# A change to a kernel

A Trainium2 kernel in raw Bass. Each change is traced through the code before it is run; then its result is given, and at the end why.

## The inputs

From the reference program:

~~~python
kernel_name = 'mk_gnn_resnorm_d2_gnn_r64_06a3cc'
~~~

The reference program's inputs, by name, type and shape:

~~~text
x: float32 [100000, 128]
src: int32 [25000]
dst: int32 [25000]
L0_gnn_W_msg: float32 [256, 128]
L0_gnn_b_msg: float32 [128]
L0_gnn_W_upd: float32 [256, 128]
L0_gnn_b_upd: float32 [128]
L1_gnn_W: float32 [128, 128]
L1_gnn_att_src: float32 [1, 4, 32]
L1_gnn_att_dst: float32 [1, 4, 32]
~~~

## The kernel

This version passes the check below. Parts that the changes do not touch are left out, as marked.

~~~python
from contextlib import ExitStack
import numpy as np
import concourse.bass as bass
from concourse import mybir
F32, BF16, F16, I32 = mybir.dt.float32, mybir.dt.bfloat16, mybir.dt.float16, mybir.dt.int32
ALU = mybir.AluOpType
ACT = mybir.ActivationFunctionType
AX = mybir.AxisListType
P = 128
EPS = 1e-5
ROOT_EPS = EPS ** 0.5
SLOPE = 0.2
BIG = 1e30
TINY = 1e-30
ROUND = 1.5 * 2.0 ** 30
NO_ROW = 1e6
LATE, LATE_COLS = 18, 196
SOFT_BACK1 = 2
SOFT_MAX = 10
SOFT_BACK2 = 15
SOFT_EXP = 18
# ... lines 22 to 28 stand in the diff
    E = src.shape[0]
    H, HD = att_src.shape[1], att_src.shape[2]
    T = -(-E // P)
    ST = 4
    NV = T // ST
    J = 4
    GROUP = P * J
# ... lines 36 to 42 stand in the diff
    D0 = C0 + NV + len(C_MORE)
    D_DENSE = NG - D0
    assert D_DENSE < NV
    assert D == P and T == NV * ST and N == FULL * GROUP + TAIL * J and NG == 4 * NV
    assert T * P - E < T and NV % 4 == 1
    NU = T // 2
    A_LOOK, A_NU = 8, 40
    EARLY = P - LATE
    LP = 126
# ... lines 52 to 61 left out
    with ExitStack() as ctx:
        def sb(name, shape, dt=F32):
            return ctx.enter_context(nc.sbuf_tensor(name, shape, dt))
        def sem(name):
            return ctx.enter_context(nc.semaphore(name))
        def sems(name, n):
            return [sem(f"{name}{k}") for k in range(n)]
        bank = ctx.enter_context(nc.psum_tensor("bank", [P, 8, 512], F32))
        rows = sb("rows", [P, T, D])
# ... lines 71 to 83 left out
        first_end = sb("first_end", [P, T])
# ... lines 85 to 88 left out
        first_w = sb("first_w", [P, H])
        first_bn = sb("first_bn", [P, 6])
        first_mv = sb("first_mv", [P, 6])
        deg = sb("deg", [P, T])
        src_half = sb("src_half", [P, T])
        count_t = sb("count_t", [P, T])
        look = sb("look", [P, 2, T + 1], F16)
        first_half = sb("first_half", [P, 1])
        ends = sb("ends", [P, 2])
# ... lines 98 to 103 stand in the diff
        keys16 = hA.rearrange("p h t -> p (h t)")[:, 0:T].bitcast(F16)
        diff16 = hA.rearrange("p h t -> p (h t)")[:, T:T + P // 2].bitcast(F16)
        src_b2 = hB.rearrange("p h t -> p (h t)")[:, 0:4 * P].rearrange("p (k c) -> p k c", k=2)
        ge = hB.rearrange("p h t -> p (h t)")[:, 4 * P:6 * P].bitcast(F16).rearrange("p (k c) -> p k c", k=2)
        carry4 = sb("carry4", [P, H])
        carry_row = sb("carry_row", [P, D])
        carry_deg = sb("carry_deg", [P, 1])
        carry_from = sb("carry_from", [P, P])
# ... lines 112 to 149 left out
        first_x1, first_h, first_sum, first_out = [y_e[:, 1, k * D:(k + 1) * D] for k in range(4)]
        first_self = x1_t[:, 0:D]
# ... lines 152 to 164 left out
        src_loaded, dst_loaded, w_loaded = sem("src_loaded"), sem("dst_loaded"), sem("w_loaded")
        att_loaded = sem("att_loaded")
        pool_const = sem("pool_const")
        keys_made, look_pe, look_ready, src_cols_saved = sem("keys_made"), sem("look_pe"), sem("look_ready"), sem("src_cols_saved")
        src_b_landed, ge_made, look_made, found = sems("src_b_landed", 4), sem("ge_made"), sem("look_made"), sem("found")
        code_made, q_made_rows = sem("code_made"), sem("q_made_rows")
        masks_made, masks_chain = sem("masks_made"), sem("masks_chain")
        setup_dve, setup_pe, weights_ready = sem("setup_dve"), sem("setup_pe"), sem("weights_ready")
        x_loaded, out_stored = sems("x_loaded", 4), sems("out_stored", 4)
        xt_made, xt_ready, yz_made = sem("xt_made"), sem("xt_ready"), sem("yz_made")
        stats_done, q_made, s_made, out_ready = sem("stats_done"), sem("q_made"), sem("s_made"), sem("out_ready")
        root_done, ms_made, root_o_done = sem("root_done"), sem("ms_made"), sem("root_o_done")
        src_landed, src_saved, scanned = sems("src_landed", 4), sems("src_saved", 2), sem("scanned")
        a1_made, at_ready, a2_made, ysrc_made = sem("a1_made"), sem("at_ready"), sem("a2_made"), sem("ysrc_made")
        carry_made, carry_ready, carry_done = sem("carry_made"), sem("carry_ready"), sem("carry_done")
        dst_landed = sems("dst_landed", 4)
        sums_made, e1_made, et_ready, e2_made = sem("sums_made"), sem("e1_made"), sem("et_ready"), sem("e2_made")
        delta_made, y_made, sq_done, r_made = sem("delta_made"), sem("y_made"), sem("sq_done"), sem("r_made")
        x1_made, e3_made, x1t_ready, e4_made = sem("x1_made"), sem("e3_made"), sem("x1t_ready"), sem("e4_made")
        a_kept = sem("a_kept")
        y_stored, node_stored = sems("y_stored", 2), sems("node_stored", 2)
        h_kept, h_stored = sem("h_kept"), sem("h_stored")
        late_idx_saved, late_idx_loaded = sem("late_idx_saved"), sem("late_idx_loaded")
        late_saved, late_loaded, late_scattered = sem("late_saved"), sem("late_loaded"), sem("late_scattered")
        due_made, h_loaded, first_h_landed, tail_carried = (sem("due_made"), sems("h_loaded", 4), sem("first_h_landed"),
                                                            sem("tail_carried"))
        ys_loaded, ds_landed = sems("ys_loaded", 4), sems("ds_landed", 4)
        sq2_done, c3_made, yt_ready, c4_made = sem("sq2_done"), sem("c3_made"), sem("yt_ready"), sem("c4_made")
        r2_made, h2_made = sem("r2_made"), sem("h2_made")
        alpha_made, soft_dve, soft_pe, soft_act = sem("alpha_made"), sem("soft_dve"), sem("soft_pe"), sem("soft_act")
        weighted, summed = sem("weighted"), sem("summed")
        sums_stored = sems("sums_stored", 4)
        first_x1_landed, first_sum_landed = sem("first_x1_landed"), sem("first_sum_landed")
        first_self_made, first_total, first_chain = sem("first_self_made"), sem("first_total"), sem("first_chain")
        first_root_done, first_fin, first_scattered = sem("first_root_done"), sem("first_fin"), sem("first_scattered")
        node_loaded = sems("node_loaded", 4)
# ... lines 201 to 206 stand in the diff
        def atleast(eng, s, value):
            if not isinstance(value, int) or value > 0:
                eng.wait_ge(s, value)
        def group(g):
            return g, g // 4, g % 4
        def over_steps(g0, step):
            for v in range(NV):
                step(v, v // 4, v % 4, group(g0 + v), v == 0)
        def b_groups(v):
            return [] if v in B_LESS else [group(B0 + v - sum(w < v for w in B_LESS))]
        def over_b_steps(step):
            for v in range(NV):
                step(v, v // 4, v % 4, b_groups(v), v == 0)
        def c_groups(v):
            g = C0 + v + sum(w < v for w in C_MORE)
            return [group(g + k) for k in range(2 if v in C_MORE else 1)]
# ... lines 223 to 228 stand in the diff
            return group(D0 + v - 1) if 0 < v <= D_DENSE else None
        def over_d_steps(step):
            for v in range(NV):
                step(v, v // 4, v % 4, d_group(v), d_prior(v))
        def batch(v):
            return v if v < 2 else 1 + v // 2
        def steps_of(b):
# ... lines 236 to 241 stand in the diff
            n, u, k = g
            return (n - 1, u - 1, 3) if k == 0 else (n - 1, u, k - 1)
        def parts_of(g):
            return TAIL if isinstance(g[0], int) and g[0] == NG - 1 else P
        def prior(g):
            return None if g[0] == 0 else before(g)
        def fills(v):
            return v // 2 + 1
# ... lines 250 to 252 left out
        def h_buf(v):
            return (node if v % 4 < 2 else e_t)[:, v % 2, :]
        def late_buf(k):
            return x_in[:, k, :] if k < 4 else out_st[:, k - 4, :]
        def step_cols(table, v):
            return table[:, bass.ds(v * ST * D, ST * D)]
# ... lines 259 to 261 left out
        def _(sp):
# ... lines 263 to 267 left out
            sp.dma_start(b_rows, b_upd.rearrange("(a d) -> a d", a=1).to_broadcast([P, D])).then_inc(w_loaded, 16)
            sp.dma_start(bm_row, b_msg.rearrange("(a d) -> a d", a=1).to_broadcast([P, D])).then_inc(w_loaded, 16)
# ... lines 270 to 279 left out
            with nc.allow_non_contiguous_dma(reason="the first destination of each partition"):
                sp.dma_start(next_first[0:P - 1, :], dst[T:P * T - T + 1 + 0:T].rearrange("(p t) -> p t", t=1)
                             ).then_inc(dst_loaded, 16)
            def load_x(g):
# ... lines 284 to 290 left out
                else:
                    sp.dma_start(x_in[:, k, :], x_main[bass.ds(n, 1)].rearrange("a p f -> (a p) f")
                                 ).then_inc(x_loaded[k], 16)
            def store_out(g):
# ... lines 295 to 300 left out
                else:
                    sp.dma_start(out_main[bass.ds(n, 1)].rearrange("a p f -> (a p) f"), out_st[:, k, :]
# ... lines 303 to 313 left out
            def load_src(u):
                atleast(sp, ge_made, u - 3)
                if u == 0:
                    sp.wait_ge(src_cols_saved, 32)
                sp.dma_start(src_buf(u), src_cols[2 * u:2 * u + 2, :].rearrange("(a t) p -> a (t p)", a=1
                                                                                ).to_broadcast([P, 2 * P])
                             ).then_inc(src_b_landed[u % 4], 16)
            def step_a(v, i, s, g, first):
# ... lines 322 to 327 left out
                if 0 <= v - A_LOOK + 3 < A_NU:
                    load_src(v - A_LOOK + 3)
# ... lines 330 to 337 left out
            def store_node(v, i, s):
                sp.wait_ge(x1_made, v + 1)
                sp.dma_start(node_rows[:, bass.ds(v * ST * D, ST * D)], node[:, s % 2, :]).then_inc(node_stored[s % 2], 16)
            def store_y(v, s):
                sp.wait_ge(y_made, v + 1)
                sp.dma_start(y_rows[:, bass.ds(v * ST * D, ST * D)], y_e[:, s % 2, :]).then_inc(y_stored[s % 2], 16)
# ... lines 344 to 346 left out
            def step_b(v, i, s, gs, first):
                for g in gs:
# ... lines 349 to 351 left out
                if not first:
# ... lines 353 to 358 left out
            def load_ys(v):
                atleast(sp, c3_made, v - 3)
                atleast(sp, sq2_done, v - 3)
                sp.dma_start(ring[:, v % 4, :], src_rows[:, bass.ds(v * ST * D, ST * D)]).then_inc(ys_loaded[v % 4], 16)
            sp.wait_ge(src_saved[0], 16 * (NV // 2 + 1))
            sp.wait_ge(src_saved[1], 16 * (NV // 2))
            sp.wait_ge(e1_made, NV)
            for v in range(4):
                load_ys(v)
# ... lines 368 to 379 stand in the diff
                    dense(g)
            over_c_steps(step_c)
            sp.wait_ge(node_stored[0], 16 * (NV // 2 + 1))
            sp.wait_ge(node_stored[1], 16 * (NV // 2))
            sp.wait_ge(h_stored, 16 * NV)
            sp.wait_ge(c3_made, NV)
            sp.wait_ge(sq2_done, NV)
            sp.wait_ge(c4_made, NV)
            def load_d(v):
                atleast(sp, total_made, v - 3)
                sp.dma_start(ring[:, v % 4, :], step_cols(node_rows, v)).then_inc(node_loaded[v % 4], 16)
                atleast(sp, parts_made, v - 3)
                sp.dma_start(h_buf(v), step_cols(h_rows, v)).then_inc(h_loaded[v % 4], 16)
            def store_sums(v):
                sp.wait_ge(summed, v * ST + ST)
                sp.dma_start(step_cols(src_rows, v), rows[:, v * ST:(v + 1) * ST, :].rearrange("p a d -> p (a d)")
                             ).then_inc(sums_stored[v % 4], 16)
            def store_late(v):
                sp.wait_ge(fin_made, v + 1)
                sp.dma_start(step_cols(late_rows, v), rows[EARLY:P, v * ST:(v + 1) * ST, :].rearrange("p a d -> p (a d)")
# ... lines 400 to 428 left out
        def _(pool):
# ... lines 430 to 443 left out
            pool.affine_select(out=head_mask, in_=head_mask, compare_op=ALU.is_ge, fill=0.0, base=0,
                               pattern=[[-HD, H]], channel_multiplier=1).then_inc(pool_const, 1)
            pool.wait_ge(pool_const, 6)
            pool.affine_select(out=head_mask, in_=head_mask, compare_op=ALU.is_ge, fill=0.0, base=HD - 1,
                               pattern=[[HD, H]], channel_multiplier=-1).then_inc(pool_const, 1)
# ... lines 449 to 452 left out
            def gather(table, idx, t, dest, landed):
                pool.indirect_dma_start(dest, None, table, bass.IndirectOffsetOnAxis(ap=idx[:, t:t + 1], axis=0)
                                        ).then_inc(landed, 16)
            def tile_of(buf, k, j):
                return buf[:, k, j * D:(j + 1) * D]
# ... lines 458 to 478 left out
            for v in range(NV):
# ... lines 480 to 482 left out
                for j in range(ST):
                    t = v * ST + j
                    pool.indirect_dma_start(tile_of(ring, k, j), None, y_rows.rearrange("p (t d) -> (p t) d", d=D),
                                            bass.IndirectOffsetOnAxis(ap=q_i[:, t:t + 1], axis=0),
# ... lines 487 to 490 left out
            pool.wait_ge(ge_made, NU)
            for dest, table, landed in ((first_x1, node_rows, first_x1_landed), (first_h, h_rows, first_h_landed)):
                pool.indirect_dma_start(dest, None, table.rearrange("p (t d) -> (p t) d", d=D),
                                        bass.IndirectOffsetOnAxis(ap=first_at[:, :], axis=0)).then_inc(landed, 16)
# ... lines 495 to 499 left out
            for v in range(NV):
                if v == NV - 1:
                    for k in range(4):
                        pool.wait_ge(sums_stored[k], 16 * ((NV - 1 - k) // 4 + 1))
                    pool.indirect_dma_start(first_sum, None, src_rows.rearrange("p (t d) -> (p t) d", d=D),
                                            bass.IndirectOffsetOnAxis(ap=first_at[:, :], axis=0)
                                            ).then_inc(first_sum_landed, 16)
                pool.wait_ge(fin_made, v + 1)
                for j in range(ST):
                    t = v * ST + j
                    pool.indirect_dma_start(out[:, :], bass.IndirectOffsetOnAxis(ap=dst_inner[0:EARLY, t:t + 1], axis=0),
                                            rows[0:EARLY, t, :], None, bounds_check=last_node, oob_is_err=False
                                            ).then_inc(out_scattered, 16)
            pool.wait_ge(late_idx_loaded, 16)
            for k in range(LS):
                pool.wait_ge(late_loaded, 16 * LS)
                for i in range(4 * k, min(4 * k + 4, LT)):
                    pool.indirect_dma_start(out[:, :], bass.IndirectOffsetOnAxis(ap=late_i[0:LP, i:i + 1], axis=0),
# ... lines 518 to 520 left out
            pool.indirect_dma_start(out[:, :], bass.IndirectOffsetOnAxis(ap=first_write[:, :], axis=0), first_out, None,
# ... lines 522 to 526 left out
        def _(pe):
# ... lines 528 to 569 left out
            def transpose4(b, buf):
                for j in range(ST):
                    mm = pe.transpose(bank[:, b, j * P:(j + 1) * P], buf[:, j * D:(j + 1) * D], ident[:, :])
# ... lines 573 to 598 left out
            def look_bank(u):
                return (6 if u < A_NU else 4) + u % 2
            def look_up(u):
                pe.wait_ge(ge_made, u + 1)
                atleast(pe, found, u - 1)
                if u == 0:
                    pe.wait_ge(look_ready, 2)
                if u == A_NU:
                    pe.wait_ge(a_kept, NV)
                for a in range(2):
                    c = a * (T + 4)
                    pe.matmul(bank[:, look_bank(u), c:c + T + 1], ge[:, u % 2, a * P:(a + 1) * P], look[:, 0, :],
                              start=True, stop=False)
                    mm = pe.matmul(bank[:, look_bank(u), c:c + T + 1], ge[:, u % 2, a * P:(a + 1) * P], look[:, 1, :],
                                   start=False, stop=True)
                mm.then_inc(look_made, 1)
            def step_a(v, i, s, g, first):
# ... lines 616 to 620 left out
                if 0 <= v - A_LOOK < A_NU:
                    look_up(v - A_LOOK)
# ... lines 623 to 632 left out
            def e2(v, s):
                pe.wait_ge(et_ready, v + 1)
                atleast(pe, y_made, v)
                if v == 0:
                    pe.wait_ge(found, A_NU)
# ... lines 638 to 647 left out
                    pe.wait_ge(carry_done, 1)
                transpose4(4, node[:, k, :]).then_inc(e3_made, 1)
            def e4(v):
                pe.wait_ge(x1t_ready, v + 1)
                for j in range(ST):
                    mm = pe.matmul(bank[:, 4 + j // 2, (j % 2) * HB:(j % 2 + 1) * HB], x1_t[:, j * P:(j + 1) * P],
                                   w_ha[:, :], start=True, stop=True)
                mm.then_inc(e4_made, 1)
# ... lines 656 to 669 stand in the diff
            pe.wait_ge(carry_ready, 1)
# ... lines 671 to 676 stand in the diff
                pe.wait_ge(soft_dve, count)
                pe.matmul(region, lhsT, rhs, start=True, stop=True).then_inc(soft_pe, 1)
            def c3(v, k):
                pe.wait_ge(ds_landed[v % 4], 16 * ST * (v // 4 + 1))
                atleast(pe, yt_ready, v)
                transpose4(1, ring[:, v % 4, :]).then_inc(c3_made, 1)
            def c4(v, k):
                pe.wait_ge(yt_ready, v + 1)
                atleast(pe, h2_made, v)
                if v == 0:
                    pe.wait_ge(soft_dve, SOFT_BACK1 + 1)
                for j in range(ST):
                    mm = pe.matmul(bank[:, 6 + j // 2, (j % 2) * HA:(j % 2 + 1) * HA], e_t[:, k, j * P:(j + 1) * P],
                                   w_ha[:, 0:HA], start=True, stop=True)
                mm.then_inc(c4_made, 1)
            def step_c(v, i, s, gs, first):
                g = gs[0]
# ... lines 694 to 704 stand in the diff
                if first:
                    soft_matmul(SOFT_BACK1, back_from[:, :], hA[:, :, 0], bank[:, 6, 0:H])
                else:
                    c4(v - 1, (s + 1) % 2)
            over_c_steps(step_c)
            make_yz(LAST_C)
            c3(NV - 1, (NV - 1) % 2)
            c4(NV - 1, (NV - 1) % 2)
            pe.wait_ge(h2_made, NV)
            soft_matmul(SOFT_MAX, ones_f[:, :], rest, bank[:, 1, :])
            soft_matmul(SOFT_BACK2, back_from[:, :], hA[:, :, 0], bank[:, 4, 0:H])
            soft_matmul(SOFT_SUM, carry_from[:, :], hA[:, :, T - 1], bank[:, 5, 0:H])
            soft_matmul(SOFT_BACK3, back_from[:, :], hA[:, :, 0], bank[:, 6, 0:H])
# ... lines 718 to 721 left out
            def total_terms(v, s):
                pe.wait_ge(parts_made, v + 1)
                pe.matmul(bank[:, 4 + s, :], ident[:, :], self_term[:, v % 2, :], start=False, stop=False)
                pe.wait_ge(summed, v * ST + ST)
                pe.matmul(bank[:, 4 + s, :], ident[:, :], rows[:, v * ST:(v + 1) * ST, :].rearrange("p a d -> p (a d)"),
                          start=False, stop=True).then_inc(total_made, 1)
            def step_d(v, i, s, g, done):
# ... lines 729 to 732 left out
                if v == 0:
                    pe.wait_ge(soft_dve, SOFT_W)
# ... lines 735 to 737 left out
            pe.matmul(bank[:, 1, 0:D], carry_from[:, :], rows[:, T - 1, :], start=True, stop=False).then_inc(tail_carried, 1)
            pe.wait_ge(first_x1_landed, 16)
            pe.matmul(bank[:, 1, 0:D], ident[:, :], first_x1, start=False, stop=False)
            pe.wait_ge(first_self_made, 1)
            pe.matmul(bank[:, 1, 0:D], ident[:, :], first_self, start=False, stop=False)
# ... lines 743 to 745 left out
        def _(act):
            def mean_square(out1, in_, squares_to):
                return nc.scalar.activation(squares_to, in_, ACT.Square, scale=float(D) ** -0.5, accum_out=out1)
            def dense_stats(g):
                n, u, k = g
                parts = parts_of(g)
                for half in range(2):
                    act.wait_ge(yz_made, 2 * n + half + 1)
                    for j in range(2):
                        last = mean_square(q_z[0:parts, half, j:j + 1], bank[0:parts, YZ_BANK + half, j * 256:j * 256 + 256],
                                           squares[0:parts, half, j, :])
                    last.then_inc(stats_done, 1)
# ... lines 758 to 761 left out
            def keep_a1(v, k):
                act.wait_ge(a1_made, v + 1)
                atleast(act, a2_made, v - 1)
                nc.scalar.copy(e_t[:, k, :], bank[:, 1, :]).then_inc(at_ready, 1)
            def keep_ysrc(v, i, s):
                act.wait_ge(a2_made, v + 1)
                atleast(act, src_saved[s % 2], 16 * (fills(v) - 1))
                nc.scalar.copy(y_src[:, s % 2, :], bank[:, 4, :]).then_inc(ysrc_made, 1)
            def step_a(v, i, s, g, first):
# ... lines 771 to 777 left out
            def keep_e1(v, k):
# ... lines 779 to 782 left out
                nc.scalar.copy(e_t[:, k, :], bank[:, 1, :]).then_inc(et_ready, 1)
            def keep_e3(v):
                act.wait_ge(e3_made, v + 1)
                atleast(act, e4_made, v)
                nc.scalar.copy(x1_t[:, :], bank[:, 4, :]).then_inc(x1t_ready, 1)
            def edge_squares(v, rows_of, used, done):
                atleast(act, used, v)
                for j in range(ST):
                    last = mean_square(ms_e[:, j:j + 1], rows_of[:, j * D:(j + 1) * D], squares_e[:, j, :])
                last.then_inc(ms_made, 1)
                act.wait_ge(ms_made, v + 1 if done is sq_done else v + 1 + NV)
                nc.scalar.activation(root_e[:, :], ms_e[:, :], ACT.Sqrt, bias=eps_col[:, 1:2]).then_inc(done, 1)
            def keep_h(v):
# ... lines 796 to 799 left out
                nc.scalar.copy(h_st.rearrange("p (b j c) -> p b j c", b=2, j=2),
                               bank[:, 4:6, 0:2 * HB].rearrange("p b (j c) -> p b j c", c=HB)[:, :, :, 0:D]).then_inc(h_kept, 1)
            def step_b(v, i, s, gs, first):
                if v >= 2:
                    keep_h(v - 2)
                for g in gs:
                    dense_stats(prior(g))
                if not first:
# ... lines 808 to 817 left out
            def keep_c3(v, k):
                act.wait_ge(c3_made, v + 1)
                atleast(act, c4_made, v - 1)
                nc.scalar.copy(e_t[:, k, :], bank[:, 1, :]).then_inc(yt_ready, 1)
            def step_c(v, i, s, gs, first):
                if not first:
                    keep_c3(v - 1, (s + 1) % 2)
                for g in gs:
# ... lines 826 to 832 left out
            act.wait_ge(soft_dve, SOFT_EXP)
            nc.scalar.activation(hB[:, :, :], hB[:, :, :], ACT.Exp).then_inc(soft_act, 1)
            act.wait_ge(soft_dve, SOFT_EXP2)
            nc.scalar.activation(hC[:, :, :], hC[:, :, :], ACT.Exp).then_inc(soft_act, 1)
            nc.scalar.activation(eps_col[:, 3:4], eps_col[:, 0:1], ACT.Sqrt, bias=eps_col[:, 1:2])
            def keep_xt_d(g):
# ... lines 839 to 844 left out
                nc.scalar.copy(dst4, src4).then_inc(xt_ready, 1)
# ... lines 846 to 850 left out
            def finish(v):
                act.wait_ge(norm_ready, batch(v) + 1)
                act.wait_ge(sums_stored[v % 4], 16 * (v // 4 + 1))
                if v < NV - 1:
                    act.wait_ge(summed, v * ST + ST + 1)
                else:
                    act.wait_ge(tail_carried, 1)
                for j in range(ST):
                    last = nc.scalar.activation(rows[:, v * ST + j, :], bank[:, 4 + v % 4, j * D:(j + 1) * D], ACT.Identity,
                                                bias=shift[:, v % 2, j:j + 1], scale=rstd[:, v % 2, j:j + 1])
                last.then_inc(fin_made, 1)
            def step_d(v, i, s, g, done):
                if g is not None:
                    keep_xt_d(g)
                if v >= 5:
                    finish(v - 3)
                if done is not None:
                    dense_stats(done)
                if v in (1, 2):
                    finish(v - 1)
                if v < 2:
                    root(v)
                elif v >= 4 and v % 2 == 0:
                    root(batch(v - 1))
            act.wait_ge(c4_made, NV)
# ... lines 876 to 886 left out
        def _(dve):
            v_ = nc.vector
            chain = {"setup": 0, "masks": 0, "soft": 0, "first": 0}
# ... lines 890 to 897 left out
            def make_masks():
# ... lines 899 to 922 left out
                mask_step(v_.tensor_tensor(first_end[:, :], in_first[:, :], is_last[:, :], ALU.mult))
                mask_step(v_.tensor_reduce(first_n[:, 1:2], first_end[:, :], AX.X, ALU.add))
# ... lines 925 to 931 left out
            def make_weights():
# ... lines 933 to 973 left out
                for bias, blocks in ((bias_yz, (0, 1)), (bias_y, (0, 0)), (bias_c, (2, 2))):
                    for c, m in enumerate(blocks):
                        last = v_.tensor_copy(bias[:, :].rearrange("p (a c) -> p a c", a=2)[:, :, c * D:(c + 1) * D],
                                              acc_b[:, m * D:(m + 1) * D].rearrange("p (u d) -> p u d", u=1
                                                                                    ).to_broadcast([P, 2, D]))
                last.then_inc(weights_ready, 1)
# ... lines 980 to 990 left out
            def finish_half(g, half):
# ... lines 992 to 1000 left out
                s2 = s_z[0:parts, half, :].rearrange("p (j u) -> p j u", u=1).to_broadcast([parts, 2, D])
                o2 = out_st[0:parts, k, half * 2 * D:(half + 1) * 2 * D].rearrange("p (j d) -> p j d", j=2)
                v_.tensor_tensor(o2, z2, s2, ALU.mult).then_inc(out_ready, 1)
            def scan_tile(v, s, j):
                t = v * ST + j
                got = bank[:, 5, j * D:(j + 1) * D]
                if isinstance(t, int) and t == 0:
                    v_.tensor_copy(rows[:, 0, :], got).then_inc(scanned, 1)
                    return
                dve.wait_ge(scanned, t)
                v_.scalar_tensor_tensor(rows[:, bass.ds(t, 1), :].rearrange("p a d -> p (a d)"),
                                        rows[:, bass.ds(t - 1, 1), :].rearrange("p a d -> p (a d)"),
                                        same[:, bass.ds(t, 1)], got, ALU.mult, ALU.add).then_inc(scanned, 1)
# ... lines 1014 to 1032 left out
            def reached(u):
                dve.wait_ge(src_b_landed[u % 4], 16 * (u // 4 + 1))
                atleast(dve, look_made, u - 1)
                v_.tensor_scalar(ge[:, u % 2, :], src_buf(u), first_half[:, :], None, ALU.is_gt).then_inc(ge_made, 1)
            def find(u):
                b = (6 if u < A_NU else 4) + u % 2
                dve.wait_ge(look_made, u + 1)
                both = bank[:, b, 0:2 * (T + 4)].rearrange("p (a t) -> p a t", a=2)
                c = 2 * u % 16
                v_.tensor_copy(counted[:, c:c + 2].rearrange("p (a t) -> p a t", t=1), both[:, :, T:T + 1])
                for a in range(2):
                    t = 2 * u + a
                    last = v_.scalar_tensor_tensor(both[:, a, 0:T], both[:, a, 0:T], src_half[:, t:t + 1], count_t[:, :],
                                                   ALU.is_equal, ALU.mult, accum_out=place[:, c + a:c + a + 1])
                last.then_inc(found, 1)
            def name_rows(m):
                t0, t1 = 8 * m, min(8 * m + 8, T)
                w = t1 - t0
                c = t0 % 16
                dve.wait_ge(found, t1 // 2)
                v_.tensor_scalar(miss[:, 0:w], place[:, c:c + w], 0.0, NO_ROW, ALU.is_equal, ALU.mult)
                v_.scalar_tensor_tensor(code[:, 0:w], counted[:, c:c + w], float(T), place[:, c:c + w], ALU.mult, ALU.add
                                        ).then_inc(code_made, 1)
                dve.wait_ge(code_made, m + 1)
                v_.scalar_tensor_tensor(q_i[:, t0:t1], code[:, 0:w], float(-T - 1), miss[:, 0:w], ALU.add, ALU.add
                                        ).then_inc(q_made_rows, 1)
            def step_a(v, i, s, g, first):
# ... lines 1060 to 1067 left out
                if 0 <= u + 1 < A_NU:
                    reached(u + 1)
                if 0 <= u - 1 < A_NU:
                    find(u - 1)
# ... lines 1072 to 1081 left out
            def col(buf, t):
                return buf[:, bass.ds(t, 1)]
            def row(t):
                return rows[:, bass.ds(t, 1), :].rearrange("p a d -> p (a d)")
            def make_sums(v, i, s):
                k = 0
                atleast(dve, y_made, v)
                for j in range(ST):
                    t = v * ST + j
                    last = v_.scalar_tensor_tensor(delta[:, k, j * D:(j + 1) * D], carry_row[:, :], col(in_first, t), row(t),
                                                   ALU.mult, ALU.add)
                last.then_inc(sums_made, 1)
            def make_delta(v, s):
# ... lines 1095 to 1097 left out
                for j in range(ST):
                    c = slice(j * D, (j + 1) * D)
                    last = v_.scalar_tensor_tensor(delta[:, 0, c], bank[:, 7, c],
                                                   col(deg, v * ST + j), delta[:, 0, c], ALU.mult, ALU.add)
                last.then_inc(delta_made, 1)
# ... lines 1103 to 1107 left out
            def make_x1(v, k, stored):
# ... lines 1109 to 1113 left out
                for j in range(ST):
                    c = slice(j * D, (j + 1) * D)
                    last = v_.tensor_scalar(node[:, k, c], y_e[:, k, c], r_e[:, j:j + 1], None, ALU.mult)
                last.then_inc(x1_made, 1)
# ... lines 1118 to 1124 left out
            def step_b(v, i, s, gs, first):
                for g in gs:
                    keep_xt(g)
                make_sums(v, i, s)
                if not first:
# ... lines 1130 to 1132 left out
                for g in gs:
# ... lines 1134 to 1141 left out
            def soft(ins, wait=True):
                chain["soft"] += 1
                ins.then_inc(soft_dve, 1)
                if wait:
                    dve.wait_ge(soft_dve, chain["soft"])
            def heads(buf):
                return buf[:, :, :]
            def bc(mask):
                return mask[:, :].rearrange("p (u t) -> p u t", u=1).to_broadcast([P, H, T])
            def back_scan(buf, first_value):
                for h in range(H):
                    last = v_.tensor_tensor_scan(buf[:, h, ::-1], not_last[:, ::-1], buf[:, h, ::-1], 0.0, ALU.mult, ALU.add)
                return last
            def add_carry(buf, mask, op=ALU.add):
                for h in range(H):
                    last = v_.scalar_tensor_tensor(buf[:, h, :], mask[:, :], carry4[:, h:h + 1], buf[:, h, :], ALU.mult, op)
                return last
            pen_last, pen_same, pen_first = node_a[:, 0, :], node_a[:, 1, :], node_a[:, 2, :]
            def spread_terms():
                dve.wait_ge(a_kept, NV)
                soft(v_.tensor_tensor(heads(hA), node_a[:, H:2 * H, :], bc(is_last), ALU.mult))
                soft(back_scan(hA, None), wait=False)
                assert chain["soft"] == SOFT_BACK1
                dve.wait_ge(soft_dve, chain["soft"])
                dve.wait_ge(soft_pe, 1)
                soft(v_.tensor_copy(carry4[:, :], bank[:, 6, 0:H]))
                soft(add_carry(hA, in_tail))
                soft(v_.tensor_tensor(heads(hC), node_a[:, 0:H, :], node_a[:, H:2 * H, :], ALU.add))
                soft(v_.scalar_tensor_tensor(heads(hC), heads(hC), SLOPE, heads(hC), ALU.mult, ALU.max))
# ... lines 1171 to 1173 left out
                soft(v_.tensor_tensor(heads(hE), heads(hC), pen_last.rearrange("p (u t) -> p u t", u=1).to_broadcast([P, H, T]),
# ... lines 1175 to 1179 left out
            def keep_h2(v, k):
# ... lines 1181 to 1185 left out
                for b in range(2):
                    last = v_.tensor_tensor(edge_a[:, :, bass.ds(v * ST + 2 * b, 2)],
                                            bank[:, 6 + b, 0:2 * HA].rearrange("p (j c) -> p c j", j=2)[:, D:HA, :],
                                            r_e[:, 2 * b:2 * b + 2].rearrange("p (u j) -> p u j", u=1
                                                                              ).to_broadcast([P, H, 2]), ALU.mult)
                last.then_inc(h2_made, 1)
            def alpha_add(v):
                now = bass.ds(v * ST, ST)
                dve.wait_ge(h2_made, v + 1)
                v_.tensor_tensor(hD[:, :, now], edge_a[:, :, now], hA[:, :, now], ALU.add).then_inc(alpha_made, 1)
            def alpha_leaky(v):
                now = bass.ds(v * ST, ST)
                dve.wait_ge(alpha_made, 3 * v + 1)
                v_.scalar_tensor_tensor(hD[:, :, now], hD[:, :, now], SLOPE, hD[:, :, now], ALU.mult, ALU.max
                                        ).then_inc(alpha_made, 1)
            def alpha_max(v):
# ... lines 1202 to 1213 stand in the diff
                if not first:
# ... lines 1215 to 1224 stand in the diff
                for g in gs[1:]:
                    keep_xt(g)
                    finish_dense(prior(g))
                if first:
# ... lines 1229 to 1240 stand in the diff
            for v in (NV - 2, NV - 1):
                alpha_add(v)
                alpha_leaky(v)
                alpha_max(v)
            dve.wait_ge(alpha_made, 3 * NV)
            for h in range(H):
                last = v_.tensor_tensor_scan(hB[:, h, :], pen_same, hE[:, h, :], -BIG, ALU.add, ALU.max)
            soft(last)
            for h in range(H):
                last = v_.tensor_scalar(rest[:, h * P:(h + 1) * P], ident[:, :], hB[:, h, T - 1:T], None, ALU.mult)
            soft(last, wait=False)
# ... lines 1252 to 1256 left out
            dve.wait_ge(soft_pe, 2)
            soft(v_.tensor_tensor(part.rearrange("p (h q) -> p h q", h=H), bank[:, 1, :].rearrange("p (h q) -> p h q", h=H),
                                  junk[:, :].rearrange("p (u q) -> p u q", u=1).to_broadcast([P, H, P]), ALU.add))
            soft(v_.tensor_reduce(carry4[:, :], part.rearrange("p (h q) -> p h q", h=H), AX.X, ALU.max))
            for h in range(H):
                last = v_.scalar_tensor_tensor(hE[:, h, :], pen_first, carry4[:, h:h + 1], hB[:, h, :], ALU.add, ALU.max)
            soft(last)
            soft(v_.tensor_tensor(heads(hA), heads(hE), bc(is_last), ALU.mult))
            soft(back_scan(hA, None), wait=False)
            assert chain["soft"] == SOFT_BACK2
            dve.wait_ge(soft_dve, chain["soft"])
            dve.wait_ge(soft_pe, 3)
            soft(v_.tensor_copy(carry4[:, :], bank[:, 4, 0:H]))
            soft(add_carry(hA, in_tail))
            soft(v_.tensor_tensor(heads(hB), heads(hD), heads(hA), ALU.subtract), wait=False)
            assert chain["soft"] == SOFT_EXP
            soft(v_.tensor_tensor(heads(hC), heads(hC), heads(hA), ALU.subtract))
            soft(v_.tensor_scalar(heads(hC), heads(hC), 0.0, None, ALU.min), wait=False)
            assert chain["soft"] == SOFT_EXP2
            dve.wait_ge(soft_act, 1)
            for h in range(H):
                last = v_.tensor_tensor_scan(hA[:, h, :], same[:, :], hB[:, h, :], 0.0, ALU.mult, ALU.add)
            soft(last, wait=False)
            assert chain["soft"] == SOFT_SUM
            dve.wait_ge(soft_dve, chain["soft"])
            dve.wait_ge(soft_pe, 4)
            soft(v_.tensor_copy(carry4[:, :], bank[:, 5, 0:H]))
            soft(add_carry(hA, in_first))
            dve.wait_ge(soft_act, 2)
            soft(v_.scalar_tensor_tensor(heads(hD), heads(hA), TINY, heads(hC), ALU.max, ALU.add))
            soft(v_.reciprocal(heads(hD), heads(hD)))
            soft(v_.tensor_tensor(heads(hA), heads(hD), bc(is_last), ALU.mult))
            soft(back_scan(hA, None), wait=False)
            assert chain["soft"] == SOFT_BACK3
            dve.wait_ge(soft_dve, chain["soft"])
# ... lines 1292 to 1314 stand in the diff
                if isinstance(t, int) and t == 0:
                    v_.tensor_copy(junk[:, 0:1], ident[:, 0:1]).then_inc(summed, 1)
                    return
                dve.wait_ge(summed, t)
                v_.scalar_tensor_tensor(row(t), row(t - 1), col(same, t), row(t), ALU.mult, ALU.add).then_inc(summed, 1)
# ... lines 1320 to 1329 stand in the diff
                if v >= 2:
                    dve.wait_ge(mv_made, batch(v - 2) + 1)
                for j in range(ST):
                    last = v_.bn_stats(bn6[:, k, j, :], bank[:, 4 + s % 4, j * D:(j + 1) * D])
                last.then_inc(stats_made, 1)
            def moments_of(b):
                k = halves_of(b)
                dve.wait_ge(stats_made, steps_of(b)[-1] + 1)
# ... lines 1338 to 1382 left out
                    finish_half(done, 1)
                if not is_end(v):
                    weight(v + 1)
            weight(0)
            over_d_steps(step_d)
            scales(batch(NV - 2))
            norms(NV - 1, NV - 1)
            moments_of(batch(NV - 1))
# ... lines 1391 to 1399 stand in the diff
            v_.tensor_tensor(first_mv[:, 1:2], first_bn[:, 2:3], first_bn[:, 5:6], ALU.add)
            first_step(v_.tensor_tensor(first_mv[:, 5:6], first_bn[:, 1:2], first_bn[:, 4:5], ALU.subtract))
            first_step(v_.scalar_tensor_tensor(first_mv[:, 5:6], first_mv[:, 5:6], 0.25, first_mv[:, 5:6], ALU.mult, ALU.mult))
            first_step(v_.scalar_tensor_tensor(first_mv[:, 1:2], first_mv[:, 1:2], 1.0 / D, first_mv[:, 5:6], ALU.mult, ALU.add),
                       wait=False)
            dve.wait_ge(first_root_done, 1)
            first_step(v_.reciprocal(first_mv[:, 3:4], first_mv[:, 2:3]))
            first_step(v_.scalar_tensor_tensor(first_mv[:, 4:5], first_mv[:, 0:1], -0.5, first_mv[:, 3:4], ALU.mult, ALU.mult),
# ... lines 1408 to 1432 left out
~~~

## The check

Each version is built for the chip and then run in the instruction-level simulator with its race detector on. The run must end, and the outputs must be finite and agree with the reference within bounds. A version can fail by a data race, a semaphore race, a deadlock, NaN or inf, wrong values, a read of memory that it has not written, or a refusal by the build. The simulator fills memory that was never written with NaN and refuses most reads of bytes that still belong to an earlier tile.

## Change 1, to the kernel above

~~~diff
--- before.py
+++ after.py
@@ -22,7 +22,7 @@
 SOFT_EXP2 = 20
 SOFT_SUM = 21
 SOFT_BACK3 = 27
-SOFT_W = 31
+SOFT_W = 30
 def build(nc, x, src, dst, w_msg, b_msg, w_upd, b_upd, w_att, att_src, att_dst, out, y_rows, src_rows, node_rows, h_rows, src_cols,
           late_rows, late_idx):
     N, D = x.shape
@@ -36,7 +36,7 @@
     FULL = N // GROUP
     TAIL = (N - FULL * GROUP) // J
     NG = FULL + 1
-    C_MORE = range(30, NV, 2)
+    C_MORE = range(2, NV, 5)
     B_LESS = range(3, NV - 4, 5)
     B0 = NV
     C0 = B0 + NV - len(B_LESS)
@@ -98,6 +98,7 @@
         heads_all = sb("heads_all", [P, 8 * H, T])
         node_a = heads_all[:, 0:2 * H, :]
         edge_a, hA, hB, hC, hD, hE = [heads_all[:, k * H:(k + 1) * H, :] for k in range(2, 8)]
+        edge_w, self_w = [buf.rearrange("p h t -> p (h t)").rearrange("p (t h) -> p t h", h=H) for buf in (hE, hD)]
         dst_i, dst_read, dst_write, iota_i = [hE[:, k, :].bitcast(I32) for k in range(4)]
         key_h, key_hi, key_lo, ones_t = [hD[:, k, :] for k in range(4)]
         src_t = hC.rearrange("p h t -> p (h t)")[:, 0:2 * P]
@@ -201,6 +202,7 @@
         parts_made, total_made, moments, norm_ready, fin_made = (sem("parts_made"), sem("total_made"), sem("moments"),
                                                                 sem("norm_ready"), sem("fin_made"))
         diff_made, m_sq_made = sem("diff_made"), sem("m_sq_made")
+        w_brought = sem("w_brought")
         stats_made, mv_made, rstd_made = sem("stats_made"), sem("mv_made"), sem("rstd_made")
         out_scattered = sem("out_scattered")
         XT_BANK, YZ_BANK = 0, 2
@@ -223,6 +225,9 @@
         def over_c_steps(step):
             for v in range(NV):
                 step(v, v // 4, v % 4, c_groups(v), v == 0)
+        def searches(v):
+            a, b = [min(A_NU + w + (w + 2) // 3, NU) for w in (v, v + 1)]
+            return range(a, b)
         def d_group(v):
             return group(D0 + v) if v < D_DENSE else None
         def d_prior(v):
@@ -236,6 +241,13 @@
             return range(b, b + 1) if b < 2 else range(2 * b - 2, min(2 * b, NV))
         def halves_of(b):
             return slice(steps_of(b)[0] % 2, steps_of(b)[-1] % 2 + 1)
+        W_FROM, W_STEPS = 2, 16
+        w_near = bank[:, 1, :].rearrange("p (k c) -> p k c", k=2)
+        def w_cols(k, v):
+            if v < W_FROM:
+                return (edge_w, self_w)[k][:, v * ST:(v + 1) * ST, :].rearrange("p j (h u) -> p (j h) u", u=1)
+            a = (v - W_FROM) % W_STEPS * ST * H
+            return w_near[:, k, a:a + ST * H].rearrange("p (g u) -> p g u", u=1)
         def is_end(v):
             return isinstance(v, int) and v == NV - 1
         def before(g):
@@ -368,12 +380,12 @@
             store_h(NV - 1)
             sp.wait_ge(y_stored[0], 16 * (NV // 2 + 1))
             sp.wait_ge(y_stored[1], 16 * (NV // 2))
-            for u in range(A_NU, A_NU + 4):
-                load_src(u)
+            for v in range(3):
+                for u in searches(v):
+                    load_src(u)
             def step_c(v, i, s, gs, first):
-                for u in (A_NU + 2 * v + 2, A_NU + 2 * v + 3):
-                    if v > 0 and u < NU:
-                        load_src(u)
+                for u in searches(v + 3):
+                    load_src(u)
                 if v > 0 and v + 3 < NV:
                     load_ys(v + 3)
                 for g in gs:
@@ -656,14 +668,15 @@
             def step_b(v, i, s, gs, first):
                 for g in gs:
                     transpose_x(g)
+                if v >= 2:
+                    e4(v - 2)
+                for g in gs:
                     make_yz(prior(g))
                 e2(v, s)
                 if not first:
                     e3(v - 1, (s + 1) % 2)
                 if not is_end(v):
                     e1(v + 1, i, s + 1)
-                if not first:
-                    e4(v - 1)
             e1(0, 0, 0)
             pe.wait_ge(scanned, T)
             pe.wait_ge(ysrc_made, NV)
@@ -671,6 +684,7 @@
             pe.matmul(bank[:, 5, 0:D], carry_from[:, :], rows[:, T - 1, :], start=True, stop=True)
             pe.matmul(bank[:, 5, D:D + 1], carry_from[:, :], deg[:, T - 1:T], start=True, stop=True).then_inc(carry_made, 1)
             over_b_steps(step_b)
+            e4(NV - 2)
             e3(NV - 1, (NV - 1) % 2)
             e4(NV - 1)
             def soft_matmul(count, lhsT, rhs, region):
@@ -694,11 +708,11 @@
                 transpose_x(g)
                 if not first:
                     c3(v - 1, (s + 1) % 2)
-                if A_NU + 2 * v < NU:
-                    look_up(A_NU + 2 * v)
+                for u in searches(v)[0:1]:
+                    look_up(u)
                 make_yz(prior(g))
-                if A_NU + 2 * v + 1 < NU:
-                    look_up(A_NU + 2 * v + 1)
+                for u in searches(v)[1:2]:
+                    look_up(u)
                 for g in gs[1:]:
                     transpose_x(g)
                     make_yz(prior(g))
@@ -1202,12 +1216,15 @@
                 now = bass.ds(v * ST, ST)
                 dve.wait_ge(alpha_made, 3 * v + 2)
                 v_.tensor_tensor(hE[:, :, now], hE[:, :, now], hD[:, :, now], ALU.max).then_inc(alpha_made, 1)
+            def end_of_four(u):
+                if u % 4 == 3 or u == NU - 1:
+                    name_rows(u // 4)
             def step_c(v, i, s, gs, first):
                 g = gs[0]
-                u0 = A_NU + 2 * v
+                now, later = searches(v), searches(v + 1)
                 if first:
-                    reached(u0)
-                    reached(u0 + 1)
+                    for u in now:
+                        reached(u)
                 if v >= 2:
                     alpha_add(v - 2)
                 keep_xt(g)
@@ -1215,10 +1232,11 @@
                     make_r2(v - 1)
                 if v >= 2:
                     alpha_leaky(v - 2)
-                if u0 < NU:
-                    find(u0)
-                    if u0 + 2 < NU:
-                        reached(u0 + 2)
+                for u in now[0:1]:
+                    find(u)
+                    end_of_four(u)
+                for u in later[0:1]:
+                    reached(u)
                 if v >= 2:
                     alpha_max(v - 2)
                 finish_dense(prior(g))
@@ -1229,12 +1247,11 @@
                     spread_terms()
                 else:
                     keep_h2(v - 1, (s + 1) % 2)
-                if u0 < NU:
-                    find(u0 + 1)
-                    if u0 + 3 < NU:
-                        reached(u0 + 3)
-                    if v % 2 == 1 or u0 + 2 == NU:
-                        name_rows((u0 + 1) // 4)
+                for u in now[1:2]:
+                    find(u)
+                    end_of_four(u)
+                for u in later[1:2]:
+                    reached(u)
             over_c_steps(step_c)
             make_r2(NV - 1)
             keep_h2(NV - 1, (NV - 1) % 2)
@@ -1292,23 +1309,30 @@
             dve.wait_ge(soft_pe, 5)
             soft(v_.tensor_copy(carry4[:, :], bank[:, 6, 0:H]))
             soft(add_carry(hA, in_tail))
-            soft(v_.tensor_tensor(heads(hE), heads(hB), heads(hA), ALU.mult))
-            soft(v_.tensor_scalar(heads(hE), heads(hE), 1.0, None, ALU.add))
+            soft(v_.tensor_tensor(edge_w.rearrange("p t h -> p h t"), heads(hB), heads(hA), ALU.mult))
             assert chain["soft"] == SOFT_W
-            soft(v_.tensor_tensor(heads(hC), heads(hC), heads(hA), ALU.mult))
-            soft(v_.tensor_scalar(heads(hC), heads(hC), 1.0, None, ALU.add))
+            soft(v_.tensor_tensor(self_w.rearrange("p t h -> p h t"), heads(hC), heads(hA), ALU.mult))
             def first_step(ins, wait=True):
                 chain["first"] += 1
                 ins.then_inc(first_chain, 1)
                 if wait:
                     dve.wait_ge(first_chain, chain["first"])
             def first_weights():
-                soft(v_.tensor_tensor(heads(hB), heads(hC), bc(first_end), ALU.mult))
+                soft(v_.tensor_tensor(heads(hB), self_w.rearrange("p t h -> p h t"), bc(first_end), ALU.mult))
                 first_step(v_.tensor_reduce(first_w[:, :], heads(hB), AX.X, ALU.add))
+            def bring_weights(c):
+                t0 = (W_FROM + c * W_STEPS) * ST
+                n = min(W_STEPS * ST, T - t0)
+                for k, kept in enumerate((edge_w, self_w)):
+                    last = v_.tensor_copy(w_near[:, k, 0:n * H], kept[:, t0:t0 + n, :].rearrange("p t h -> p (t h)"))
+                last.then_inc(w_brought, 1)
+                dve.wait_ge(w_brought, c + 1)
             def weight(v):
-                r = rows[:, bass.ds(v * ST, ST), :].rearrange("p j (h c) -> p j h c", c=HD)
-                w = hE[:, :, bass.ds(v * ST, ST)].rearrange("p h (j u) -> p j h u", u=1).to_broadcast([P, ST, H, HD])
-                v_.tensor_tensor(r, r, w, ALU.mult).then_inc(weighted, 1)
+                r = rows[:, bass.ds(v * ST, ST), :].rearrange("p j (h c) -> p (j h) c", c=HD)
+                if v >= W_FROM and (v - W_FROM) % W_STEPS == 0:
+                    bring_weights((v - W_FROM) // W_STEPS)
+                w = w_cols(0, v).to_broadcast([P, ST * H, HD])
+                v_.scalar_tensor_tensor(r, w, 1.0, r, ALU.add, ALU.mult).then_inc(weighted, 1)
             def edge_sum(v, j):
                 t = v * ST + j
                 dve.wait_ge(weighted, v + 1)
@@ -1320,10 +1344,10 @@
             def self_part(v, s):
                 k = s % 2
                 dve.wait_ge(h_loaded[v % 4], 16 * (v // 4 + 1))
-                hd = h_buf(v).rearrange("p (j h c) -> p j h c", h=H, c=HD)
-                w = hC[:, :, bass.ds(v * ST, ST)].rearrange("p h (j u) -> p j h u", u=1).to_broadcast([P, ST, H, HD])
-                v_.tensor_tensor(self_term[:, k, :].rearrange("p (j h c) -> p j h c", h=H, c=HD), hd, w, ALU.mult
-                                 ).then_inc(parts_made, 1)
+                hd = h_buf(v).rearrange("p (g c) -> p g c", c=HD)
+                w = w_cols(1, v).to_broadcast([P, ST * H, HD])
+                v_.scalar_tensor_tensor(self_term[:, k, :].rearrange("p (g c) -> p g c", c=HD), w, 1.0, hd, ALU.add, ALU.mult
+                                        ).then_inc(parts_made, 1)
             def norms(v, s):
                 k = s % 2
                 dve.wait_ge(total_made, v + 1)
@@ -1391,9 +1415,9 @@
             scales(batch(NV - 1))
             first_weights()
             dve.wait_ge(first_h_landed, 16)
-            v_.tensor_tensor(first_self.rearrange("p (h c) -> p h c", c=HD), first_h.rearrange("p (h c) -> p h c", c=HD),
-                             first_w[:, :].rearrange("p (h u) -> p h u", u=1).to_broadcast([P, H, HD]), ALU.mult
-                             ).then_inc(first_self_made, 1)
+            v_.scalar_tensor_tensor(first_self.rearrange("p (h c) -> p h c", c=HD),
+                                    first_w[:, :].rearrange("p (h u) -> p h u", u=1).to_broadcast([P, H, HD]), 1.0,
+                                    first_h.rearrange("p (h c) -> p h c", c=HD), ALU.add, ALU.mult).then_inc(first_self_made, 1)
             dve.wait_ge(first_total, 1)
             first_step(v_.bn_stats(first_bn[:, :], bank[:, 1, 0:D]))
             v_.tensor_tensor(first_mv[:, 0:1], first_bn[:, 1:2], first_bn[:, 4:5], ALU.add)
~~~

### Trace

1. Hunks in order.
- `SOFT_W` goes from 31 to 30.
- `C_MORE` becomes `range(2, NV, 5)`: `c_groups`, `D0`.
- `edge_w`, `self_w`: views of `hE`, `hD` with t outer and h inner.
- New semaphore `w_brought`.
- `searches(v)`: range of lookups u for each C step.
- `w_near` (all of PSUM bank 1) and `w_cols`.
- SP: `load_src` follows `searches`.
- PE B phase: `e4` moves from the end of a step (v-1) to the next step's start (v-2), with `e4(NV - 2)` after the loop.
- PE C phase: `look_up` follows `searches`.
- DVE C phase: `find`, `reached`, `name_rows` follow `searches`.
- DVE weights: the +1 moves into `scalar_tensor_tensor`; `bring_weights` fills bank 1; `self_part` and `first_self` likewise.

2. Sizes. `LATE_COLS = 196`, T = 4·NV, NV % 4 == 1 and 2(T+4) ≤ 512 columns fit T = 196, NV = 49, NU = 98, H = 4, HD = 32. These are taken as the sizes. The old `C_MORE` 30..48 has 10 members; the new 2,7,..,47 has 10. `D0` = C0+59 and `D_DENSE` are unchanged. Step 48 formerly had two groups ending at C0+58; now g = C0+48+10 = C0+58. The last C group is the same, so `make_yz(LAST_C)` still names it.

3. Coverage of `searches`. Starts a(v) = 40+v+(v+2)//3: v=0:40, 1:42, 2:43, 3:44, 4:46, 12:56, 13:58, 42:96, 43:98. Each step has at most two, covered by the slices `[0:1]` and `[1:2]`. All of 40..97 appear, ending in step 42.

4. Can SP's loads jam? Before the loop u = 40..43 are loaded, as formerly. Step v then loads `searches(v + 3)`; a(v+3) = a(v)+4, so each load waits for `ge` of u-4, which lies in `searches(v)`. At v=0 u=44 needs `ge_made` 41, given by `reached(40)` under `if first`; u=45 needs 42, given by `reached(41)`. For v=9, u=57 needs 54; `reached(53)` is in DVE step 8. SP never waits on a later step of DVE. The four-slot reuse is ordered by the same `atleast(sp, ge_made, u - 3)`.

5. DVE and PE over lookups. Step 0: `find(40)`, `reached(42)` (needs `look_made` 41, satisfied by `look_up(40)`), `find(41)`. Step 2: now 43, later 44, 45: `reached(44)` needs 43, `reached(45)` needs 44, which is `look_up(43)` of the same step, already waited by `find(43)`. PE step 3: `look_up(44)` needs `ge_made` 45 and `found` 43; `look_up(45)` needs 46 and `found` 44, all from DVE step 2. Step 12, now both a double-search and a two-group step: `look_up(57)` needs `reached(57)`, at the end of DVE step 11, and `found` 56 from `find(55)`. Its PE place is before the second group; `find(57)` comes after `keep_h2(11)`, whose `c4(11)` follows on PE without needing `found` 58. No cycle. `ge` slot u%2 is rewritten only after `look_made` u-1.

6. Names. `end_of_four`: u=43 gives m=10, t1=88, `found` 44 = u+1. u=97 gives m=24, t 192..196, `found` 98. m rises by one each call, so `code_made` m+1 matches. `counted`/`place` hold eight lookups.

7. Do slower names starve the pool gather? The pool's wait before each C gather is left out. The tiles of step v need lookups up to at most 2v+3; after DVE step v, all below 41+v+(v+3)//3 are found. At v=20 that is 43 against 68; at v=36, 75 against 90; by 42 all are found. Ample lead for any wait on the tiles that the step gathers.

8. `e4` move. At PE step v: `e4(v-2)`, then `e3(v-1)`. `e4(v-2)` waits `x1t_ready` v-1, from `keep_e3(v-2)`, whose `e3` ran in PE step v-1; `keep_e3(v-1)` waits `e4_made` v-1, now in the same PE step but before `e3(v-1)`. ACT step v opens with `keep_h(v - 2)`, and `dense_stats` for this step follow it; PE issues `e4(v-2)` before `make_yz`. Agreement. Bank 4 order stays e3, e4, e3. At the tail the loop ends with e4(46), then e4(47), e3(48), e4(48): each index once. The bodies guarding `h_kept`/`a_kept`, including DVE's copy into `node_a`, are left out; the sequence of bank 4/5 writers is the same as formerly, so counted waits keep their meaning. Ahead of e4 in its new place stand only `transpose_x` calls of its step, needing bank 0 freed by earlier `keep_xt`.

9. `SOFT_W`. After `SOFT_BACK3` = 27: copy 28, `add_carry` 29, `edge_w` 30. The assert holds. PE's wait of 30 in step 0 still covers the bank 6 read at 28. `self_w` is 31 and waited on DVE.

10. Overlap in those writes? `edge_w` (hE) is written from hB, hA; `self_w` (hD) from hC, hA. Neither output shares memory with its inputs. hD's last reader was the `is_last` product. Whether a D-phase buffer elsewhere aliases hD is in left-out lines; no printed line does so after this point.

11. Operand legality. Rows merge as (j h) because the stride of j is D = H·HD: [P,16,32]. `w_cols` gives [P,16,1] broadcast to the same. For v ≥ 2 in0 is PSUM and in1 SBUF; the Trainium skill's PSUM page allows VectorE at most one tensor input from PSUM, so this holds. For v < 2 both are SBUF at partition 0. Writes by `tensor_copy` into bank 1 are fp32, a 4-byte dtype. Arithmetic: (w+1)·r equals the old product.

12. `bring_weights` ranges: c=0 tiles 8..71, c=1 72..135, c=2 136..195, n=60, 240 columns. v=48 reads 224..240. Triggered by `weight(2)`, `weight(18)`, `weight(34)`. `dve.wait_ge(w_brought, c + 1)` stands between the copies and their first read.

13. Is old self weight lost when c advances? `weight(18)` is called at the end of step 17. `self_part` has no printed call; nothing after the loop calls it, and `total_terms(v, s)` needs `parts_made` v+1, so it belongs in step v, ahead of the closing `weight(v + 1)`. Both are VectorE; the reuse is read-then-write, likely ordered by the wait for `summed` in `edge_sum`, if one of those stands between them.

14. Bank 1 against PE. In D the printed PE user is the tail `pe.matmul(bank[:, 1, 0:D], carry_from ...)`. Before it, `total_terms` for v=48 waits `parts_made` 49, incremented by the last `w_near` reader; `weight(48)` precedes that, with `edge_sum` waiting `weighted`. Earlier users, c3 and `SOFT_MAX`, were read before the soft chain continued. Dense work names banks 0, 2 and 3, sums 4..7.

15. First row. `first_w` now sums w without 1, and the 1 is added with `first_h`. With one first end per partition, the result equals the old one. With none, the value is finite but differs; whether that row is written depends on `first_write`, built in left-out lines from masks such as `first_n`, and a partition without an end closes no row. `first_step` waits before the read.

16. Weighing. No ordering gap, illegal operand or stuck count was found. The riskiest access is `w_near` in bank 1 beside the tail matmul, closed by `pe.wait_ge(parts_made, v + 1)`. What remains is hidden aliasing of hD and the unseen D step order. Forecast: it passes.

Verdict before the run: it passes the check (chance of passing: 85 in 100).

### Result

The version passed the check. It also gave the right result on a Trainium2 chip.

## Why change 1 passed

A near version failed with a data race:

~~~text
PsumBankConflict: PSUM bank conflict (core 0): Activation WRITE(bank) and the earlier DVE READ(bank) both use PSUM bank 1, partitions 0-31, and nothing orders them: the earlier instruction is DVE instruction #2940 and engine Activation is only synchronized with DVE instructions through #2937.
[cut]
~~~

From that version to this one (the hunks that bear on the fault; one other is left out):

~~~diff
--- before.py
+++ after.py
@@ -242,11 +242,11 @@
         def halves_of(b):
             return slice(steps_of(b)[0] % 2, steps_of(b)[-1] % 2 + 1)
-        W_STEPS = 6
-        w_slot = bank[:, 1, D:D + 2 * W_STEPS * 2 * ST * H].rearrange("p (s k c) -> p s k c", s=2, k=2)
+        W_FROM, W_STEPS = 2, 16
+        w_near = bank[:, 1, :].rearrange("p (k c) -> p k c", k=2)
         def w_cols(k, v):
-            if v < W_STEPS:
+            if v < W_FROM:
                 return (edge_w, self_w)[k][:, v * ST:(v + 1) * ST, :].rearrange("p j (h u) -> p (j h) u", u=1)
-            a = v % W_STEPS * ST * H
-            return w_slot[:, v // W_STEPS % 2, k, a:a + ST * H].rearrange("p (g u) -> p g u", u=1)
+            a = (v - W_FROM) % W_STEPS * ST * H
+            return w_near[:, k, a:a + ST * H].rearrange("p (g u) -> p g u", u=1)
         def is_end(v):
             return isinstance(v, int) and v == NV - 1
@@ -874,21 +874,7 @@
                                                 bias=shift[:, v % 2, j:j + 1], scale=rstd[:, v % 2, j:j + 1])
                 last.then_inc(fin_made, 1)
-            def keep_weights(c):
-                if c == 1:
-                    act.wait_ge(soft_dve, SOFT_W + 1)
-                    act.wait_ge(soft_pe, 2)
-                if c >= 3:
-                    act.wait_ge(weighted, W_STEPS * (c - 1))
-                    act.wait_ge(parts_made, W_STEPS * (c - 1))
-                n = min(W_STEPS * ST, T - c * W_STEPS * ST)
-                for k, kept in enumerate((edge_w, self_w)):
-                    last = nc.scalar.copy(w_slot[:, c % 2, k, 0:n * H],
-                                          kept[:, c * W_STEPS * ST:c * W_STEPS * ST + n, :].rearrange("p t h -> p (t h)"))
-                last.then_inc(w_kept, 1)
             def step_d(v, i, s, g, done):
                 if g is not None:
                     keep_xt_d(g)
-                if v == 2 or (v > W_STEPS and v % W_STEPS == 3 and (v // W_STEPS + 1) * W_STEPS < NV):
-                    keep_weights(v // W_STEPS + 1)
                 if v >= 5:
                     finish(v - 3)
@@ -1335,8 +1321,15 @@
                 soft(v_.tensor_tensor(heads(hB), self_w.rearrange("p t h -> p h t"), bc(first_end), ALU.mult))
                 first_step(v_.tensor_reduce(first_w[:, :], heads(hB), AX.X, ALU.add))
+            def bring_weights(c):
+                t0 = (W_FROM + c * W_STEPS) * ST
+                n = min(W_STEPS * ST, T - t0)
+                for k, kept in enumerate((edge_w, self_w)):
+                    last = v_.tensor_copy(w_near[:, k, 0:n * H], kept[:, t0:t0 + n, :].rearrange("p t h -> p (t h)"))
+                last.then_inc(w_brought, 1)
+                dve.wait_ge(w_brought, c + 1)
             def weight(v):
                 r = rows[:, bass.ds(v * ST, ST), :].rearrange("p j (h c) -> p (j h) c", c=HD)
-                if v >= W_STEPS:
-                    dve.wait_ge(w_kept, v // W_STEPS)
+                if v >= W_FROM and (v - W_FROM) % W_STEPS == 0:
+                    bring_weights((v - W_FROM) // W_STEPS)
                 w = w_cols(0, v).to_broadcast([P, ST * H, HD])
                 v_.scalar_tensor_tensor(r, w, 1.0, r, ALU.add, ALU.mult).then_inc(weighted, 1)
~~~

The easiest place to break was the refill of PSUM bank 1 while weights are still being read from it. Here VectorE does the refill: `bring_weights` writes `w_near`, and `weight` and `self_part` read it. No second engine enters the bank in the printed code until the tail matmuls. `dve.wait_ge(w_brought, c + 1)` orders each refill before its first reader, which matters because the Trainium skill's VectorE page warns that the DRAIN after each VectorE op does not make a same-engine read-after-write safe.

In the near version ScalarE filled `w_slot`, whose two halves both lie in bank 1. For c >= 3 its waits for `weighted` and `parts_made` of `W_STEPS * (c - 1)` clear only the half being overwritten; for c = 2 neither is waited for. VectorE could still be reading the other half. The message names that kind of pair: an Activation write against DVE read #2940, with Activation synchronized only through #2937. It is likely a `keep_weights` copy, though the message does not name the call. The deciding rule, from the PSUM page and the message, is that two engines need ordering per bank and quadrant; disjoint columns do not help.

The later TensorE use of bank 1 follows `pe.wait_ge(parts_made, v + 1)` with v = 48.

The trace in hindsight. One detail is false: step 5 says that the counts `look_up(44)` and `look_up(45)` wait for all come from DVE step 2, but `found` 43 comes from `find(42)`, which `searches(1)` places in DVE step 1. That is earlier, so the ordering argument stands. Steps 12 to 14 decided it: three refills, tiles 8..71, 72..135 and 136..195, each waited for, on the engine that reads them, with TensorE held by `parts_made` 49. Step 14 tested TensorE but did not state why a ScalarE refill would have been unsafe.

Step 13 rests on the left-out body of `step_d` for the place of `self_part`. Steps 7, 8, 10 and 15 rest on left-out lines for the gather's waits, the `h_kept` guards, aliasing of `hD` and `first_write`. The pass settles these doubts only for the checked inputs; a partition without a row end was not shown run.

To carry over. When operands are staged in PSUM, check which engine refills the bank and which reads it: halves with disjoint columns in one bank do not separate two engines, while a refill on the reading engine still needs at least a wait or an explicit drain before the first read.
